# Page-masked multi-head attention between two mixture-of-experts feed-forward passes

A Trainium2 kernel in raw Bass, and a series of changes to it. Each change is traced through the code, then its result is given.

The kernel runs a mixture-of-experts feed-forward, an attention layer with rotary positions and a page mask, and the same feed-forward again, on 2048 rows of width 128. The queries and keys are split into three bfloat16 pieces and stacked in `packed`, so that one matmul yields the score together with the shift and the mask. Before the softmax, a loop of `NG` = 4 rounds finds each row's maximum: the sync engine fills `packed`, the tensor engine computes 64 blocks of score rows, in turn in the two halves of PSUM, the vector engine reduces them into `top`, the tensor engine transposes `top` into bank 0, and the vector engine negates it into `topT`, which the sync engine stores to `shift_dram`. In the feed-forward, the scalar and vector engines scale the expert outputs into `prod`, and the vector engine and the Pool engine add them through `pair` and `quad`. Semaphores written by hand order everything between engines, and some of them get opening increments that stand for a round before the first.

## The inputs

The reference program's inputs, by name, type and shape:

~~~text
L0_attn_x: float32 [1, 2048, 128]
L0_attn_wq: float32 [128, 128]
L0_attn_w_down: float32 [128, 64]
L0_attn_wk_up: float32 [64, 128]
L0_attn_wv_up: float32 [64, 128]
L0_attn_wo: float32 [128, 128]
L0_ffn_in_proj_w: float32 [384, 128]
L0_ffn_in_proj_b: float32 [384]
L0_ffn_out_proj_w: float32 [128, 128]
L0_ffn_out_proj_b: float32 [128]
L0_ffn_ln1_g: float32 [128]
L0_ffn_ln1_b: float32 [128]
L0_ffn_ln2_g: float32 [128]
L0_ffn_ln2_b: float32 [128]
L0_ffn_wg: float32 [128, 8]
L0_ffn_w1: float32 [8, 128, 512]
L0_ffn_b1: float32 [8, 512]
L0_ffn_w2: float32 [8, 512, 128]
L0_ffn_b2: float32 [8, 128]
~~~

## The kernel

This version passes the check below. Parts that the changes do not touch are left out, as marked.

~~~python
from contextlib import ExitStack
import numpy as np
import concourse.bass as bass
from concourse import mybir
from concourse.alu_op_type import AluOpType as ALU
ACT = mybir.ActivationFunctionType
AX = mybir.AxisListType.X
F32 = mybir.dt.float32
BF16 = mybir.dt.bfloat16
P = 128
D = 128
S = 2048
T = S // P
G = 4
GT = T // G
GW = GT * P
E = 8
FF = 512
FC = FF // P
CAP = S // E
H = 16
HD = D // H
NG = 4
GH = H // NG
PAGE = 32
PAGES = S // PAGE
EPS = 1e-5
SCALE = float(HD) ** -0.5
MASKED = -1e30
Q_PIECE = (0, 0, 0, 1, 1, 2)
K_PIECE = (0, 1, 2, 0, 1, 0)
SHIFT_ROW = len(Q_PIECE) * HD
MASK_ROW = P - PAGES
VC = 32
def score_banks():
    banks = []
    for c in range(G):
        for j in range(GT * c):
            banks += [[(h, j, GW * c, GW, 0)] for h in range(GH)]
        j, q = GT * c, GW * c
        banks += [[(h, j, q, 4 * P, 0)] for h in range(GH)]
        banks += [[(h, j + 1, q + P, 3 * P, 0), (h, j + 3, q + 3 * P, P, 3 * P)] for h in range(GH)]
        banks += [[(h, j + 2, q + 2 * P, 2 * P, 0), (h + 1, j + 2, q + 2 * P, 2 * P, 2 * P)]
                  for h in range(0, GH, 2)]
    return banks
BANKS = score_banks()
SETS = 2
NE = SETS * len(BANKS) // 2
NB = SETS * len(BANKS) // 4
EB = 3
PB = 4
OB = 2
LAG = 2
assert len(BANKS) % 4 == 0 and NB % PB == 0
def chunk_of(block):
    return block[2] // GW
def previous_exp(n):
    return n - EB if n >= EB else max(m for m in range(NE) if m % EB == n % EB) - NE
def build(nc, a, out):
    with ExitStack() as ctx:
        def sb(name, shape, dt=F32):
            return ctx.enter_context(nc.sbuf_tensor(name, shape, dt))
        def sem(name):
            return ctx.enter_context(nc.semaphore(name))
        ps = ctx.enter_context(nc.psum_tensor("ps", [P, 8, 512], F32))
# ... lines 66 to 100 left out
        def rows(k):
            return arena[:, S * k:S * (k + 1)].rearrange("p (t d) -> p t d", d=D)
# ... lines 103 to 136 left out
        piece_dram = nc.dram_tensor("piece_dram", [2, 3, H, HD, S], BF16).ap()
        shift_dram = nc.dram_tensor("shift_dram", [H, S], F32).ap()
        shift3_dram = nc.dram_tensor("shift3_dram", [3, H, S], BF16).ap()
# ... lines 140 to 156 left out
        v_mm, v_ready, v_staged, piece_out = (sem(n) for n in ("v_mm", "v_ready", "v_staged", "piece_out"))
        max_in, max_mm, max_read, top_mm, top_ready, top_out = (sem(n) for n in
            ("max_in", "max_mm", "max_read", "top_mm", "top_ready", "top_out"))
        shift_in, shift_ready, shift_out = (sem(n) for n in ("shift_in", "shift_ready", "shift_out"))
        score_mm, exp_done, pv_done = sem("score_mm"), sem("exp_done"), sem("pv_done")
        o_copied, o_turned, den_ready, o_read = (sem(n) for n in ("o_copied", "o_turned", "den_ready", "o_read"))
        out_mm, stored = sem("out_mm"), sem("stored")
        block = ctx.enter_context(nc.Block())
        def norm_no(n, k):
            return 4 * n + k
        def turn_no(n, k):
            return 4 * n + k
        def cols(g):
            return slice(GW * g, GW * (g + 1))
        def bank_tiles(b):
            return ps[:, b, :].rearrange("p (t d) -> p t d", d=D)
        def rows_of(v, n=GT):
            return v.unsqueeze(1).to_broadcast([P, n, D])
        SMALL = 5
        PACK_DMAS = len(Q_PIECE) + len(K_PIECE)
        @block.sync
        def _(sp):
            for g in range(G):
                sp.dma_start(x_tm[:, GT * g:GT * (g + 1), :],
                             a["x"][cols(g), :].rearrange("(t p) d -> p t d", p=P)).then_inc(x_in[g], 16)
            for dst, src in ((ident[:], a["ident"]), (tri_bf[:], a["tri"].bitcast(BF16)), (tile_is[:], a["tile_is"]),
                             (rank[:], a["rank"].partition_broadcast(P)),
                             (fold[:, 12416:13440], a["e_is"].partition_broadcast(P))):
                sp.dma_start(dst, src).then_inc(const_in, 16)
            for dst, src in ((wv, a["wv"]), (woT, a["woT"]), (bv, a["bv"]), (ob_rep, a["ob"].partition_broadcast(P)),
                             (g1c[:], a["g1c"]), (lnb[:], a["lnb"].partition_broadcast(P)), (wg[:], a["wg"])):
                sp.dma_start(dst, src).then_inc(mha_in, 16)
            sp.dma_start(b1_t, a["b1_t"]).then_inc(fold_in, 16)
            for t in range(T):
                sp.dma_start(b2_rep[E * t:E * (t + 1), :], a["b2"]).then_inc(fold_in, 16)
            for e in range(E):
                sp.dma_start(w1T[:, e, :, :], a["w1T"][e].rearrange("(p c) d -> p c d", c=FC)).then_inc(w_in[e], 16)
                sp.dma_start(w2[:, e, :, :], a["w2"][e].rearrange("(p c) d -> p c d", c=FC)).then_inc(w_in[e], 16)
            for dst, src in ((wqo[:, 0, :], a["wq"]), (wqo[:, 1, :], a["wo"]), (wdu[:, 0, :], a["w_downT"]),
                             (wdu[:, 1, :], a["wk_up"]), (wdu[:, 2, :], a["wv_up"])):
                sp.dma_start(dst, src).then_inc(att_in, 16)
            for i, dst in enumerate((cos, sin)):
                for h in range(H):
                    sp.dma_start(dst[HD * h:HD * (h + 1), :], a["rope"][i]).then_inc(rope_in, 16)
            sp.wait_ge(prep_mm, PREP_MM)
            sp.wait_ge(prep_dve, PREP_DVE)
            for s in range(SETS):
                for side in range(2):
                    for h in range(GH):
                        sp.dma_start(packed[SHIFT_ROW:P, s, side, h, :], a["template"][side].bitcast(BF16)).then_inc(template_in, 16)
            for g in range(G):
                for side in range(2):
                    sp.wait_ge(low_piece, 2 * g + side + 1)
                    dst = piece_dram[side, :, :, :, cols(g)].rearrange("k h d n -> (h d) k n")
                    sp.dma_start(dst, piece[:, side, :, cols(g)]).then_inc(piece_out, 16)
            sp.wait_ge(piece_out, 16 * 2 * G)
            sp.wait_ge(template_in, 16 * SETS * 2 * GH)
            def load_packed(s, first_head, done):
                for side, pieces in enumerate((Q_PIECE, K_PIECE)):
                    for b, k in enumerate(pieces):
                        src = piece_dram[side, k, bass.ds(first_head, GH), :, :].rearrange("h d n -> d h n")
                        sp.dma_start(packed[HD * b:HD * (b + 1), s, side, :, :], src).then_inc(done, 16)
            sp.sem_inc(top_out, 16)
            with sp.Fori(0, NG) as g:
                sp.wait_ge(top_mm, g + 1)
                load_packed(0, g * GH, max_in)
                sp.wait_ge(top_ready, g + 2)
                dst = shift_dram[bass.ds(g * GH, GH), :].rearrange("h (t p) -> (h t) p", p=P)
                sp.dma_start(dst, topT[:, :]).then_inc(top_out, 16)
            sp.wait_ge(top_out, 16 + 16 * NG)
            sp.dma_start(shift, shift_dram[:, :]).then_inc(shift_in, 16)
            sp.wait_ge(shift_ready, 4)
            sp.dma_start(shift3_dram.rearrange("k h n -> h k n"), shift3).then_inc(shift_out, 16)
            sp.wait_ge(shift_out, 16)
            for g in range(NG):
                if g >= SETS:
                    sp.wait_ge(score_mm, (g - SETS + 1) * NE // SETS)
                load_packed(g % SETS, g * GH, packed_in[g % SETS])
                sp.dma_start(packed[SHIFT_ROW:SHIFT_ROW + 3, g % SETS, 0, :, :],
                             shift3_dram[:, GH * g:GH * (g + 1), :]).then_inc(packed_in[g % SETS], 16)
            for g in range(G):
# ... lines 238 to 242 left out
        def _(pool):
            def ln_rsqrt(no, g):
                pool.wait_ge(ln_stats, G * no + g + 1)
                pool.tensor_scalar(var_eps[:, GT * g:GT * (g + 1)], mv[:, GT * g:GT * (g + 1), 1], EPS, None, ALU.add).then_inc(ln_var, 1)
                pool.wait_ge(ln_var, G * no + g + 1)
                pool.tensor_tensor(rstd[:, GT * g:GT * (g + 1)], var_eps[:, GT * g:GT * (g + 1)], neg_half[:],
                                   ALU.pow).then_inc(ln_rstd, 1)
            pool.memset(neg_half[:], -0.5).then_inc(prep_pool, 1)
            pool.wait_ge(prep_pool, 1)
            for g in range(G):
                ln_rsqrt(norm_no(0, 0), g)
            pool.wait_ge(mha_in, 16 * 7)
            pool.tensor_scalar(lnb[:, 2:4, :], lnb[:, 2:4, :], 0.5, None, ALU.mult).then_inc(prep_pool, 1)
            pool.wait_ge(const_in, 16 * SMALL)
            pool.wait_ge(fold_in, 16 * (1 + T))
            for c in range(FC):
                pool.tensor_tensor(b1_only[:, c, :, :, :].rearrange("p e t f -> p e (t f)"),
                                   b1_t[:, c, :].unsqueeze(2).to_broadcast([P, E, T * E]),
                                   e_is.rearrange("p e t f -> p e (t f)"), ALU.mult).then_inc(prep_pool, 1)
            def feed_forward(n):
                if n:
                    for g in range(G):
                        ln_rsqrt(norm_no(n, 0), g)
                pool.wait_ge(prep_pool, 2)
                for g in range(G):
                    t = slice(GT * g, GT * (g + 1))
                    if n == 0:
                        pool.wait_ge(x_in[g], 16)
                    pool.tensor_tensor(xb[:, t, :], x_tm[:, t, :], rows_of(lnb[:, 3, :]), ALU.add).then_inc(xb_ready, 1)
                for g in range(G):
                    ln_rsqrt(norm_no(n, 1), g)
                for g in range(G):
                    t = slice(GT * g, GT * (g + 1))
                    pool.wait_ge(normed, G * (3 * n + 1) + g + 1)
                    pool.tensor_tensor(y1[:, t, :], y[:, t, :], rows_of(lnb[:, 0, :]), ALU.mult).then_inc(y1_ready, 1)
                    pool.wait_ge(y1_ready, 2 * (G * n + g) + 1)
                    pool.tensor_tensor(y1[:, t, :], y1[:, t, :], rows_of(lnb[:, 1, :]), ALU.add).then_inc(y1_ready, 1)
                if n == 0:
                    pool.wait_ge(prep_dve, 4)
                    pool.tensor_tensor(b12_big[:], b12[:].unsqueeze(1).to_broadcast([P, T, D]),
                                       tile_is[:].unsqueeze(2).to_broadcast([P, T, D]), ALU.mult).then_inc(prep_pool, 1)
                for t in range(T):
                    k = T * n + t
                    pool.wait_ge(pair_ready, k + 1)
                    if t >= 2:
                        pool.wait_ge(z_ready, k - 1)
                    q = quad[:, t % 2, :]
                    pool.tensor_tensor(q, pair[:, t % 2, 0:2 * D], pair[:, t % 2, 2 * D:4 * D],
                                       ALU.add).then_inc(quad_ready, 1)
                    pool.wait_ge(quad_ready, 2 * k + 1)
                    pool.tensor_tensor(q[:, 0:D], q[:, 0:D], q[:, D:2 * D], ALU.add).then_inc(quad_ready, 1)
                    pool.wait_ge(quad_ready, 2 * k + 2)
                    if t % GT == 0:
                        pool.wait_ge(bias_read, G * n + t // GT + 1)
                    pool.tensor_tensor(y[:, t, :], q[:, 0:D], y1[:, t, :], ALU.add).then_inc(z_ready, 1)
                    if t >= 5 and t % GT == 1:
                        ln_rsqrt(norm_no(n, 2), t // GT - 1)
                ln_rsqrt(norm_no(n, 2), G - 1)
# ... lines 301 to 304 left out
            for w in range(2 * G):
# ... lines 306 to 308 left out
                pool.tensor_tensor(rope[:, w % 2, 2, :], rope[:, w % 2, 0, :], rope[:, w % 2, 1, :],
                                   ALU.add).then_inc(rotated, 1)
            pool.wait_ge(v_ready, G)
            pool.wait_ge(v_staged, 1)
# ... lines 313 to 320 left out
        def _(act):
            def copy_turned(no, g, bank, dst):
                act.wait_ge(turned, G * no + g + 1)
                nc.scalar.activation(dst[:, cols(g)], ps[:, bank, :], ACT.Copy).then_inc(copied, 1)
            def feed_forward(n):
                for g in range(G):
                    copy_turned(turn_no(n, 0), g, g % 2, xT)
                if n == 0:
                    act.wait_ge(mha_in, 16 * 7)
                for g in range(G):
                    act.wait_ge(turned, G * turn_no(n, 1) + g + 1)
                    nc.scalar.activation(y1T[:, cols(g)], ps[:, 4 + g % 2, :], ACT.Identity,
                                         bias=g1c[:, 1:2], scale=g1c[:, 0:1]).then_inc(copied, 1)
                act.wait_ge(logit_sub, n + 1)
                nc.scalar.activation(expo, logit, ACT.Exp).then_inc(exp_ready, 1)
                if n == 0:
                    for b in range(2):
                        act.wait_ge(prep_mm, 3 + b)
                        nc.scalar.activation(w12[:, 512 * b:512 * (b + 1)], ps[:, b, :], ACT.Copy).then_inc(prep_act, 1)
                act.wait_ge(coef_mm, n + 1)
                nc.scalar.activation(coefT[:], ps[:, 2, 0:P], ACT.Copy).then_inc(coefT_ready, 1)
                for t in range(T):
                    k = T * n + t
                    act.wait_ge(expert_mm, k + 1)
                    act.wait_ge(coef_ready, n + 1)
                    if t >= 2:
                        act.wait_ge(pair_ready, k - 1)
                    for e in range(E // 2, E):
                        ins = nc.scalar.activation(prod[:, t % 2, D * e:D * (e + 1)],
                                                   ps[:, 2 * (t % 3) + 1, D * (e - E // 2):D * (e - E // 2 + 1)],
                                                   ACT.Copy, scale=coef[:, t, e:e + 1])
                    ins.then_inc(high_ready, 1)
            feed_forward(0)
            for g in range(G):
# ... lines 355 to 380 left out
        def _(dve):
            def ln_stats_of(no, g, src):
                for t in range(GT * g, GT * (g + 1)):
                    ins = dve.bn_stats(stats[:, t, :], src[:, t, :])
                ins.then_inc(ln_part, 1)
                dve.wait_ge(ln_part, G * no + g + 1)
                for t in range(GT * g, GT * (g + 1)):
                    ins = dve.bn_aggr(mv[:, t, :], stats[:, t, :])
                ins.then_inc(ln_stats, 1)
            def normalise(no, turn, g, src, dst):
                dve.wait_ge(ln_stats, G * no + g + 1)
                dve.wait_ge(ln_rstd, G * no + g + 1)
                for t in range(GT * g, GT * (g + 1)):
                    ins = dve.tensor_scalar(dst[:, t, :], src[:, t, :], mv[:, t, 0:1], rstd[:, t:t + 1],
                                            ALU.subtract, ALU.mult)
                ins.then_inc(normed, 1)
                assert turn is not None
            def feed_forward(n):
# ... lines 399 to 406 left out
                if n == 0:
                    dve.wait_ge(mha_in, 16 * 7)
                    dve.tensor_copy(bv_rep, bv.to_broadcast([P, D])).then_inc(prep_dve, 1)
                    dve.wait_ge(const_in, 16 * SMALL)
                    dve.wait_ge(prep_mm, 2)
                    dve.tensor_tensor(w_mha[:], ps[:, 7, 0:D], ident[:], ALU.add).then_inc(prep_dve, 1)
                    dve.tensor_tensor(b_mha[:], ps[:, 7, D:2 * D], ob_rep, ALU.add).then_inc(prep_dve, 1)
                    dve.wait_ge(prep_dve, 3)
                for g in range(G):
                    t = slice(GT * g, GT * (g + 1))
                    dve.wait_ge(mha_mm, G * n + g + 1)
                    dve.tensor_tensor(y[:, t, :], bank_tiles(2 + g % 2), rows_of(b_mha[:]), ALU.add).then_inc(mha_read, 1)
                    dve.wait_ge(mha_read, G * n + g + 1)
                    ln_stats_of(norm_no(n, 1), g, y)
# ... lines 421 to 423 left out
                def over_experts(v):
                    return v.unsqueeze(2).to_broadcast([P, T, E])
                dve.wait_ge(logit_mm, G * n + G)
                dve.tensor_reduce(row_max[:], lg, AX, ALU.max).then_inc(route, 1)
                dve.wait_ge(route, 5 * n + 1)
                dve.tensor_tensor(logit, lg, over_experts(row_max[:]), ALU.subtract).then_inc(logit_sub, 1)
                if n == 0:
                    dve.wait_ge(prep_mm, 5)
                    dve.tensor_tensor(b12[:], ps[:, 3, 0:D], b2_rep, ALU.add).then_inc(prep_dve, 1)
                    dve.wait_ge(prep_mm, 6)
                    dve.tensor_copy(wkv[:].rearrange("p a d -> p (a d)"), ps[:, 4, 0:2 * D]).then_inc(prep_dve, 1)
                dve.wait_ge(exp_ready, n + 1)
                dve.tensor_reduce(row_sum[:], expo, AX, ALU.add).then_inc(route, 1)
                dve.scalar_tensor_tensor(ranked, expo, 1.0, rank[:], ALU.is_ge, ALU.mult).then_inc(route, 1)
                dve.wait_ge(route, 5 * n + 3)
                dve.reciprocal(gate[:], row_sum[:]).then_inc(route, 1)
# ... lines 440 to 442 left out
                                  ALU.is_equal).then_inc(pick_ready, 1)
                dve.tensor_tensor(pick[:], ranked, over_experts(row_pick[:]), ALU.is_equal).then_inc(pick_ready, 1)
                dve.wait_ge(place_mm, n + 1)
                dve.wait_ge(pick_ready, 2 * n + 2)
                place = ps[:, 7, 0:T * E].rearrange("p (t e) -> p t e", e=E)
                dve.scalar_tensor_tensor(pick[:], place, float(CAP), pick[:], ALU.is_le, ALU.mult).then_inc(z_part, 1)
                dve.wait_ge(z_part, 1 + n * (1 + G))
                dve.tensor_tensor(coef, pick[:], over_experts(gate[:]), ALU.mult).then_inc(coef_ready, 1)
                dve.wait_ge(coef_ready, n + 1)
                def sum_pair(t):
                    k = T * n + t
                    dve.wait_ge(high_ready, k + 1)
                    dve.wait_ge(low_ready, k + 1)
                    if t >= 2:
                        dve.wait_ge(quad_ready, 2 * (k - 2) + 1)
                    dve.tensor_tensor(pair[:, t % 2, :], prod[:, t % 2, 0:4 * D], prod[:, t % 2, 4 * D:8 * D],
                                      ALU.add).then_inc(pair_ready, 1)
                def stats_z(g):
                    dve.wait_ge(z_ready, T * n + GT * (g + 1))
                    ln_stats_of(norm_no(n, 2), g, y)
                def finish(g):
                    for t in range(GT * g, GT * (g + 1)):
                        ins = dve.scalar_tensor_tensor(y[:, t, :], y[:, t, :], mv[:, t, 0:1], lnb[:, 2, :],
                                                       ALU.subtract, ALU.mult)
                    ins.then_inc(z_part, 1)
                    dve.wait_ge(z_part, n * (1 + G) + 1 + g + 1)
                    dve.wait_ge(ln_rstd, G * norm_no(n, 2) + g + 1)
                    dve.wait_ge(xb_ready, G * n + g + 1)
                    for t in range(GT * g, GT * (g + 1)):
                        ins = dve.scalar_tensor_tensor(x_tm[:, t, :], y[:, t, :], rstd[:, t:t + 1], xb[:, t, :],
                                                       ALU.mult, ALU.add)
                    ins.then_inc(x_new, 1)
                for t in range(T):
                    k, g = T * n + t, t // GT
                    if t % GT == 0:
                        dve.wait_ge(bias_mm, G * n + g + 1)
                        dve.wait_ge(y1_ready, 2 * (G * n + g) + 2)
                        tt = slice(t, t + GT)
                        dve.tensor_tensor(y1[:, tt, :], y1[:, tt, :], bank_tiles(6 + g % 2), ALU.add).then_inc(bias_read, 1)
                    dve.wait_ge(expert_mm, k + 1)
                    if t >= 2:
                        dve.wait_ge(pair_ready, k - 1)
                    dve.tensor_tensor(prod[:, t % 2, 0:4 * D].rearrange("p (e d) -> p e d", d=D),
                                      ps[:, 2 * (t % 3), :].rearrange("p (e d) -> p e d", d=D),
                                      coef[:, t, 0:E // 2].unsqueeze(2).to_broadcast([P, E // 2, D]),
                                      ALU.mult).then_inc(low_ready, 1)
                    if t >= 1:
                        sum_pair(t - 1)
                    if t >= 5 and t % GT == 1:
                        stats_z(g - 1)
                    if t >= 7 and t % GT == 3:
                        finish(g - 1)
                sum_pair(T - 1)
                stats_z(G - 1)
                dve.wait_ge(ln_stats, G * norm_no(n, 2) + G)
                finish(G - 1)
            feed_forward(0)
            for g in range(G):
                dve.wait_ge(x_new, g + 1)
                ln_stats_of(norm_no(0, 3), g, x_tm)
            for g in range(G):
                normalise(norm_no(0, 3), 2, g, x_tm, xn)
            dve.wait_ge(att_in, 16 * 5)
            for k, w in enumerate((wqo[:, 0, :], wkv[:, 0, :])):
                even_odd = w.rearrange("p (n two) -> p n two", two=2)
                to = wsw[:, k, :].rearrange("p (n two) -> p n two", two=2)
                dve.tensor_scalar(to[:, :, 0], even_odd[:, :, 1], -1.0, None, ALU.mult).then_inc(prep_dve, 1)
                dve.tensor_copy(to[:, :, 1], even_odd[:, :, 0]).then_inc(prep_dve, 1)
            dve.wait_ge(rope_in, 16 * 2 * H)
            for w in range(2 * G + 2):
                if w < 2 * G:
                    g, side = w // 2, w % 2
                    dve.wait_ge(proj_mm, w + 1)
                    if w >= 2:
                        dve.wait_ge(rotated, w - 1)
                    for k, table in enumerate((cos, sin)):
                        dve.tensor_tensor(rope[:, w % 2, k, :], ps[:, 4 * (g % 2) + 2 * side + k, :],
                                          table[:, cols(g)], ALU.mult).then_inc(rope_part, 1)
                if 1 <= w <= 2 * G:
                    v = w - 1
                    dve.wait_ge(high_piece, v + 1)
                    if v >= 2:
                        dve.wait_ge(low_piece, v - 1)
                    dve.tensor_tensor(rope[:, v % 2, 3, :], rope[:, v % 2, 2, :], piece[:, v % 2, 0, cols(v // 2)],
                                      ALU.subtract).then_inc(rest_ready, 1)
                if w >= 2:
                    v = w - 2
                    dve.wait_ge(mid_piece, v + 1)
                    dve.tensor_tensor(piece[:, v % 2, 2, cols(v // 2)], rope[:, v % 2, 3, :],
                                      piece[:, v % 2, 1, cols(v // 2)], ALU.subtract).then_inc(low_piece, 1)
            dve.memset(top[:, GH * T:P], 0.0).then_inc(max_read, 2)
            dve.sem_inc(top_ready, 1)
            with dve.Fori(0, NG) as gg:
                for m in range(GH * T):
                    t = m % T
                    dve.wait_ge(max_mm, gg * (GH * T) + m + 1)
                    flat = ps[:, 4 * (m % 2):4 * (m % 2) + 4, :].rearrange("p b n -> p (b n)")
                    dve.tensor_reduce(top[:, m:m + 1], flat[:, 0:P * (t + 1)], AX, ALU.max).then_inc(max_read, 1)
                dve.wait_ge(top_mm, gg + 2)
                dve.wait_ge(top_out, gg * 16 + 16)
                dve.tensor_scalar(topT[:], ps[0:GH * T, 0, 0:P], -1.0, None, ALU.mult).then_inc(top_ready, 1)
            dve.wait_ge(shift_in, 16)
            dve.tensor_copy(shift3[:, 0, :], shift).then_inc(shift_ready, 1)
            dve.wait_ge(shift_ready, 1)
            dve.tensor_tensor(shift_rest, shift, shift3[:, 0, :], ALU.subtract).then_inc(shift_ready, 1)
            dve.wait_ge(shift_ready, 2)
            dve.tensor_copy(shift3[:, 1, :], shift_rest).then_inc(shift_ready, 1)
            dve.wait_ge(shift_ready, 3)
            dve.tensor_tensor(shift3[:, 2, :], shift_rest, shift3[:, 1, :], ALU.subtract).then_inc(shift_ready, 1)
            dve.sem_inc(o_read, OB)
            with dve.Fori(0, NG // SETS) as i:
                for s in range(SETS):
                    for c in range(G):
# ... lines 556 to 562 left out
                        dve.wait_ge(den_ready, no + 1)
                        dst = attn_tm[:, GT * c:GT * (c + 1), bass.ds(i * (SETS * GH * HD) + s * GH * HD, GH * HD)]
                        dve.tensor_tensor(dst.rearrange("p t (h d) -> p t h d", d=HD), turned_o[:, :, :, 0:HD],
                                          den[:, b, :, :].unsqueeze(3).to_broadcast([P, GT, GH, HD]),
                                          ALU.mult).then_inc(o_read, 1)
            for g in range(G):
                t = slice(GT * g, GT * (g + 1))
                dve.wait_ge(out_mm, g + 1)
                dve.tensor_tensor(x_tm[:, t, :], x_tm[:, t, :], bank_tiles(2 + g % 2), ALU.add).then_inc(x_new, 1)
            feed_forward(1)
        @block.tensor
        def _(pe):
            def turn(no, g, bank, src, free=None):
                pe.wait_ge(normed, G * (no - (no > 3)) + g + 1)
                if g >= 2:
                    pe.wait_ge(copied, G * no + g - 1)
                for k in range(GT):
                    ins = pe.transpose(ps[:, bank, P * k:P * (k + 1)], src[:, GT * g + k, :], ident[:])
                ins.then_inc(turned, 1)
            def by_tile(bank, g, lhs, rhs, done):
                for k in range(GT):
                    n = P * (GT * g + k)
                    ins = pe.matmul(ps[:, bank, D * k:D * (k + 1)], lhs[:, n:n + P], rhs, start=True, stop=True)
                ins.then_inc(done, 1)
            def feed_forward(n):
# ... lines 588 to 639 left out
                pe.wait_ge(coef_ready, n + 1)
                pe.transpose(ps[:, 2, 0:P], coef.rearrange("p t e -> p (t e)"), ident[:]).then_inc(coef_mm, 1)
                pe.wait_ge(coefT_ready, n + 1)
                if n == 0:
# ... lines 644 to 646 left out
                for t in range(T):
# ... lines 648 to 655 left out
                    if t >= 3:
                        pe.wait_ge(low_ready, k - 2)
                        pe.wait_ge(high_ready, k - 2)
                    for b in range(2):
                        ins = pe.matmul(ps[:, 2 * (t % 3) + b, :], y1T[:, P * t:P * (t + 1)],
# ... lines 661 to 666 left out
            for w in range(2 * G):
                g, side = w // 2, w % 2
                pe.wait_ge(copied, G * 2 + (g + 1 if g == 0 else G))
                if g >= 2:
                    pe.wait_ge(rope_part, 2 * (w - 4) + 2)
                for k, lhs in enumerate(((wqo[:, 0, :], wsw[:, 0, :]), (wkv[:, 0, :], wsw[:, 1, :]))[side]):
                    ins = pe.matmul(ps[:, 4 * (g % 2) + 2 * side + k, :], lhs, xT[:, cols(g)], start=True, stop=True)
                ins.then_inc(proj_mm, 1)
            pe.wait_ge(rope_part, 2 * 6)
            for g in range(G):
                by_tile(g, g, xT, wkv[:, 1, :], v_mm)
            pe.wait_ge(v_ready, G)
            pe.wait_ge(rope_part, 2 * 2 * G)
            pe.sem_inc(top_mm, 1)
            with pe.Fori(0, NG) as gg:
                pe.wait_ge(max_in, gg * (16 * PACK_DMAS) + 16 * PACK_DMAS)
                pe.wait_ge(top_ready, gg + 1)
                for m in range(GH * T):
                    h, t = m // T, m % T
                    pe.wait_ge(max_read, gg * (GH * T) + m + 1)
                    for n in range(0, P * (t + 1), 512):
                        w = min(512, P * (t + 1) - n)
                        ins = pe.matmul(ps[:, 4 * (m % 2) + n // 512, 0:w], packed[:, 0, 0, h, P * t:P * (t + 1)],
                                        packed[:, 0, 1, h, n:n + w], start=True, stop=True)
                    ins.then_inc(max_mm, 1)
                pe.wait_ge(max_read, gg * (GH * T) + GH * T + 2)
                pe.transpose(ps[:, 0, 0:P], top[:], ident[:]).then_inc(top_mm, 1)
            pe.wait_ge(top_ready, 1 + NG)
            pe.sem_inc(pv_done, PB)
            with pe.Fori(0, NG // SETS) as i:
                def scores(n):
                    s, first = n // (NE // SETS), 2 * (n % (NE // SETS))
                    if first == 0:
                        pe.wait_ge(packed_in[s], i * (16 * (PACK_DMAS + 1)) + 16 * (PACK_DMAS + 1))
                    pe.wait_ge(exp_done, i * NE + (EB + previous_exp(n) + 1))
                    for b in range(2):
                        for h, j, q, w, col in BANKS[first + b]:
                            ins = pe.matmul(ps[:, 2 * (n % EB) + b, col:col + w], packed[:, s, 1, h, P * j:P * (j + 1)],
                                            packed[:, s, 0, h, q:q + w], start=True, stop=True)
                    ins.then_inc(score_mm, 1)
                def values(m):
# ... lines 708 to 721 left out
                def turn_output(k):
                    pe.wait_ge(o_copied, i * (SETS * G) + k + 1)
                    for j in range(GT):
                        ins = pe.transpose(ps[:, 6 + k % G % OB, P * j:P * (j + 1)], o_sb[:, k % OB, P * j:P * (j + 1)], ident[:])
                    ins.then_inc(o_turned, 1)
                turning = {min(s * (NB // SETS) + CHUNK_END[c] + LAG, NB - 1): s * G + c for s in range(SETS) for c in range(G)}
                scores(0)
                scores(1)
                for m in range(NB):
# ... lines 731 to 734 left out
                    if m in turning:
                        turn_output(turning[m])
            pe.wait_ge(o_read, OB + NG * G)
            for g in range(G + 1):
                if g < G:
                    if g >= 2:
                        pe.wait_ge(copied, G * 3 + g - 1)
                    for k in range(GT):
                        ins = pe.transpose(ps[:, g % 2, P * k:P * (k + 1)], attn_tm[:, GT * g + k, :], ident[:])
                    ins.then_inc(turned, 1)
                if g >= 1:
                    pe.wait_ge(copied, G * 3 + g)
                    if g >= 3:
                        pe.wait_ge(x_new, G + g - 2)
                    by_tile(2 + (g - 1) % 2, g - 1, oT, wqo[:, 1, :], out_mm)
            feed_forward(1)
PREP_MM, PREP_DVE = 6, 5
CHUNK_END = [max(n for n, bank in enumerate(BANKS) if chunk_of(bank[0]) == c) // 4 for c in range(G)]
def bf16_bits(x):
    return (x.astype(np.float32).view(np.uint32) >> 16).astype(np.uint16)
def constants():
    inv = 1.0 / 10000.0 ** (np.arange(0, HD, 2, dtype=np.float32) / HD)
    ang = np.outer(np.arange(S, dtype=np.float32), inv)
    rope = np.stack([np.cos(ang), np.sin(ang)]).astype(np.float32)
    rope = np.ascontiguousarray(np.repeat(rope.transpose(0, 2, 1), 2, axis=1))
    te = np.arange(P)
    page = np.arange(S) // PAGE
    q_side = np.zeros((P - SHIFT_ROW, S))
    k_side = np.zeros((P - SHIFT_ROW, S))
    k_side[0:3] = 1
    rel = MASK_ROW - SHIFT_ROW
    q_side[rel:] = np.arange(PAGES)[:, None] > page[None, :]
    k_side[rel:] = np.where(np.arange(PAGES)[:, None] == page[None, :], MASKED, 0.0)
    return {
        "ident": np.eye(P, dtype=np.float32),
        "tri": bf16_bits(np.stack([np.triu(np.ones((P, P))), np.ones((P, P))], axis=1)),
        "tile_is": (te[:, None] // E == np.arange(T)[None, :]).astype(np.float32),
        "rank": np.tile(E - np.arange(E, dtype=np.float32), T),
        "e_is": np.ascontiguousarray(np.broadcast_to((np.arange(E)[:, None, None] == np.arange(E)[None, None, :]),
                                                     (E, T, E)).astype(np.float32)).reshape(-1),
        "rope": rope,
        "template": bf16_bits(np.stack([q_side, k_side])),
    }
def kernel(**inputs):
    import concourse.bacc as _bacc
    from concourse.bass_utils import run_bass_kernel_spmd as _run
    v = {k: np.asarray(x) for k, x in inputs.items()}
    arrays = {
        "x": v["L0_attn_x"].reshape(S, D),
        "wv": v["L0_ffn_in_proj_w"][2 * D:3 * D], "bv": v["L0_ffn_in_proj_b"][2 * D:3 * D].reshape(D, 1),
        "woT": v["L0_ffn_out_proj_w"].T, "ob": v["L0_ffn_out_proj_b"],
        "g1c": np.stack([v["L0_ffn_ln1_g"], v["L0_ffn_ln1_b"]], axis=1),
        "lnb": np.stack([v["L0_ffn_ln1_g"], v["L0_ffn_ln1_b"], v["L0_ffn_ln2_g"], v["L0_ffn_ln2_b"]]),
        "wg": v["L0_ffn_wg"], "w1T": v["L0_ffn_w1"].transpose(0, 2, 1), "w2": v["L0_ffn_w2"],
        "b1_t": v["L0_ffn_b1"].reshape(E, P, FC).transpose(1, 2, 0), "b2": v["L0_ffn_b2"],
        "wq": v["L0_attn_wq"], "wo": v["L0_attn_wo"], "w_downT": v["L0_attn_w_down"].T,
        "wk_up": v["L0_attn_wk_up"], "wv_up": v["L0_attn_wv_up"],
    }
    arrays.update(constants())
    arrays = {k: np.ascontiguousarray(x) for k, x in arrays.items()}
    nc = _bacc.Bacc("TRN2", target_bir_lowering=False, num_devices=1)
    a = {k: nc.dram_tensor(f"in_{k}", x.shape, mybir.dt.from_np(x.dtype), kind="ExternalInput").ap()
         for k, x in arrays.items()}
    out = nc.dram_tensor("out_rows", (S, D), F32, kind="ExternalOutput").ap()
    build(nc, a, out)
    r = _run(nc, [{f"in_{k}": x for k, x in arrays.items()}], core_ids=[0])
    return r.results[0]["out_rows"].reshape(1, S, D)
~~~

## The check

Each version is built for the chip and then run in the instruction-level simulator with its race detector on. The run must end, and the outputs must be finite and agree with the reference within bounds. A version can fail by a data race (a PSUM bank conflict among them), a semaphore race, a deadlock, NaN or inf, wrong values, a read of memory that it has not written, or a refusal by the build. The simulator fills memory that was never written with NaN and refuses most reads of bytes that still belong to an earlier tile.

## Change 1, to the kernel above

~~~diff
--- before.py
+++ after.py
@@ -216,14 +216,13 @@
                     for b, k in enumerate(pieces):
                         src = piece_dram[side, k, bass.ds(first_head, GH), :, :].rearrange("h d n -> d h n")
                         sp.dma_start(packed[HD * b:HD * (b + 1), s, side, :, :], src).then_inc(done, 16)
-            sp.sem_inc(top_out, 16)
             with sp.Fori(0, NG) as g:
-                sp.wait_ge(top_mm, g + 1)
+                sp.wait_ge(top_mm, g)
                 load_packed(0, g * GH, max_in)
-                sp.wait_ge(top_ready, g + 2)
+                sp.wait_ge(top_ready, g + 1)
                 dst = shift_dram[bass.ds(g * GH, GH), :].rearrange("h (t p) -> (h t) p", p=P)
                 sp.dma_start(dst, topT[:, :]).then_inc(top_out, 16)
-            sp.wait_ge(top_out, 16 + 16 * NG)
+            sp.wait_ge(top_out, 16 * NG)
             sp.dma_start(shift, shift_dram[:, :]).then_inc(shift_in, 16)
             sp.wait_ge(shift_ready, 4)
             sp.dma_start(shift3_dram.rearrange("k h n -> h k n"), shift3).then_inc(shift_out, 16)
~~~

The change removes the sync engine's opening increment of `top_out` and lowers by one round the counts that this engine waits for on `top_mm`, `top_ready` and `top_out`. Two things are to be checked: whether `wait_ge(top_ready, g + 1)` holds each DMA out of `topT` until that round's `topT` is written, and whether `wait_ge(top_mm, g)` holds `load_packed` until the tensor engine has finished with `packed`.

`topT` is written by `dve.tensor_scalar(topT[:], ...)`, which adds 1 to `top_ready` in each round. Ahead of its loop the vector engine has already executed `dve.sem_inc(top_ready, 1)`. In round 0 the sync engine now asks for a `top_ready` of 1, and that opening increment alone meets it.

The write of `topT` stands behind `dve.wait_ge(top_out, gg * 16 + 16)`, which is 16 in round 0. With `sp.sem_inc(top_out, 16)` deleted, those 16 come from the DMA out of `topT` itself. The first DMA therefore reads `topT` before its first write is allowed, and takes bytes that were never written.

The tensor engine still executes `pe.sem_inc(top_mm, 1)`, so at `g` = 1 `wait_ge(top_mm, g)` is met without round 0's transpose, and `load_packed` may overwrite `packed` under round 0's matmuls. That is a second fault. The sync engine issues round 0's `sp.dma_start(dst, topT[:, :])` before it reaches that wait, so the unwritten `topT` is met first.

Verdict: it reads memory that it has not written, or goes out of bounds.

Result: the version read memory that it had not written, or went out of bounds.

~~~text
RuntimeError: Attempt to read data for sbuf tensor topT (id: 43) accessed memory that's uninitialized
~~~

## Change 2, to the kernel above

~~~diff
--- before.py
+++ after.py
@@ -179,7 +179,7 @@
             for g in range(G):
                 sp.dma_start(x_tm[:, GT * g:GT * (g + 1), :],
                              a["x"][cols(g), :].rearrange("(t p) d -> p t d", p=P)).then_inc(x_in[g], 16)
-            for dst, src in ((ident[:], a["ident"]), (tri_bf[:], a["tri"].bitcast(BF16)), (tile_is[:], a["tile_is"]),
+            for dst, src in ((ident[:], a["ident"]), (tri_bf[:], a["tri"]), (tile_is[:], a["tile_is"]),
                              (rank[:], a["rank"].partition_broadcast(P)),
                              (fold[:, 12416:13440], a["e_is"].partition_broadcast(P))):
                 sp.dma_start(dst, src).then_inc(const_in, 16)
@@ -203,7 +203,7 @@
             for s in range(SETS):
                 for side in range(2):
                     for h in range(GH):
-                        sp.dma_start(packed[SHIFT_ROW:P, s, side, h, :], a["template"][side].bitcast(BF16)).then_inc(template_in, 16)
+                        sp.dma_start(packed[SHIFT_ROW:P, s, side, h, :], a["template"][side]).then_inc(template_in, 16)
             for g in range(G):
                 for side in range(2):
                     sp.wait_ge(low_piece, 2 * g + side + 1)
@@ -216,14 +216,13 @@
                     for b, k in enumerate(pieces):
                         src = piece_dram[side, k, bass.ds(first_head, GH), :, :].rearrange("h d n -> d h n")
                         sp.dma_start(packed[HD * b:HD * (b + 1), s, side, :, :], src).then_inc(done, 16)
-            sp.sem_inc(top_out, 16)
             with sp.Fori(0, NG) as g:
-                sp.wait_ge(top_mm, g + 1)
+                sp.wait_ge(top_mm, g)
                 load_packed(0, g * GH, max_in)
-                sp.wait_ge(top_ready, g + 2)
+                sp.wait_ge(top_ready, g + 1)
                 dst = shift_dram[bass.ds(g * GH, GH), :].rearrange("h (t p) -> (h t) p", p=P)
                 sp.dma_start(dst, topT[:, :]).then_inc(top_out, 16)
-            sp.wait_ge(top_out, 16 + 16 * NG)
+            sp.wait_ge(top_out, 16 * NG)
             sp.dma_start(shift, shift_dram[:, :]).then_inc(shift_in, 16)
             sp.wait_ge(shift_ready, 4)
             sp.dma_start(shift3_dram.rearrange("k h n -> h k n"), shift3).then_inc(shift_out, 16)
@@ -531,15 +530,14 @@
                     dve.tensor_tensor(piece[:, v % 2, 2, cols(v // 2)], rope[:, v % 2, 3, :],
                                       piece[:, v % 2, 1, cols(v // 2)], ALU.subtract).then_inc(low_piece, 1)
             dve.memset(top[:, GH * T:P], 0.0).then_inc(max_read, 2)
-            dve.sem_inc(top_ready, 1)
             with dve.Fori(0, NG) as gg:
                 for m in range(GH * T):
                     t = m % T
                     dve.wait_ge(max_mm, gg * (GH * T) + m + 1)
                     flat = ps[:, 4 * (m % 2):4 * (m % 2) + 4, :].rearrange("p b n -> p (b n)")
                     dve.tensor_reduce(top[:, m:m + 1], flat[:, 0:P * (t + 1)], AX, ALU.max).then_inc(max_read, 1)
-                dve.wait_ge(top_mm, gg + 2)
-                dve.wait_ge(top_out, gg * 16 + 16)
+                dve.wait_ge(top_mm, gg + 1)
+                dve.wait_ge(top_out, gg * 16)
                 dve.tensor_scalar(topT[:], ps[0:GH * T, 0, 0:P], -1.0, None, ALU.mult).then_inc(top_ready, 1)
             dve.wait_ge(shift_in, 16)
             dve.tensor_copy(shift3[:, 0, :], shift).then_inc(shift_ready, 1)
@@ -677,10 +675,9 @@
                 by_tile(g, g, xT, wkv[:, 1, :], v_mm)
             pe.wait_ge(v_ready, G)
             pe.wait_ge(rope_part, 2 * 2 * G)
-            pe.sem_inc(top_mm, 1)
             with pe.Fori(0, NG) as gg:
                 pe.wait_ge(max_in, gg * (16 * PACK_DMAS) + 16 * PACK_DMAS)
-                pe.wait_ge(top_ready, gg + 1)
+                pe.wait_ge(top_ready, gg)
                 for m in range(GH * T):
                     h, t = m // T, m % T
                     pe.wait_ge(max_read, gg * (GH * T) + m + 1)
@@ -691,7 +688,7 @@
                     ins.then_inc(max_mm, 1)
                 pe.wait_ge(max_read, gg * (GH * T) + GH * T + 2)
                 pe.transpose(ps[:, 0, 0:P], top[:], ident[:]).then_inc(top_mm, 1)
-            pe.wait_ge(top_ready, 1 + NG)
+            pe.wait_ge(top_ready, NG)
             pe.sem_inc(pv_done, PB)
             with pe.Fori(0, NG // SETS) as i:
                 def scores(n):
@@ -750,30 +747,30 @@
             feed_forward(1)
 PREP_MM, PREP_DVE = 6, 5
 CHUNK_END = [max(n for n, bank in enumerate(BANKS) if chunk_of(bank[0]) == c) // 4 for c in range(G)]
-def bf16_bits(x):
-    return (x.astype(np.float32).view(np.uint32) >> 16).astype(np.uint16)
 def constants():
+    import ml_dtypes
+    bf16 = ml_dtypes.bfloat16
     inv = 1.0 / 10000.0 ** (np.arange(0, HD, 2, dtype=np.float32) / HD)
     ang = np.outer(np.arange(S, dtype=np.float32), inv)
     rope = np.stack([np.cos(ang), np.sin(ang)]).astype(np.float32)
     rope = np.ascontiguousarray(np.repeat(rope.transpose(0, 2, 1), 2, axis=1))
     te = np.arange(P)
     page = np.arange(S) // PAGE
-    q_side = np.zeros((P - SHIFT_ROW, S))
-    k_side = np.zeros((P - SHIFT_ROW, S))
+    q_side = np.zeros((P - SHIFT_ROW, S), bf16)
+    k_side = np.zeros((P - SHIFT_ROW, S), bf16)
     k_side[0:3] = 1
     rel = MASK_ROW - SHIFT_ROW
     q_side[rel:] = np.arange(PAGES)[:, None] > page[None, :]
     k_side[rel:] = np.where(np.arange(PAGES)[:, None] == page[None, :], MASKED, 0.0)
     return {
         "ident": np.eye(P, dtype=np.float32),
-        "tri": bf16_bits(np.stack([np.triu(np.ones((P, P))), np.ones((P, P))], axis=1)),
+        "tri": np.stack([np.triu(np.ones((P, P))), np.ones((P, P))], axis=1).astype(bf16),
         "tile_is": (te[:, None] // E == np.arange(T)[None, :]).astype(np.float32),
         "rank": np.tile(E - np.arange(E, dtype=np.float32), T),
         "e_is": np.ascontiguousarray(np.broadcast_to((np.arange(E)[:, None, None] == np.arange(E)[None, None, :]),
                                                      (E, T, E)).astype(np.float32)).reshape(-1),
         "rope": rope,
-        "template": bf16_bits(np.stack([q_side, k_side])),
+        "template": np.stack([q_side, k_side]),
     }
 def kernel(**inputs):
     import concourse.bacc as _bacc
~~~

The change drops the opening increments of `top_out`, `top_ready` and `top_mm`, lowers the waits on them by one round, and builds `tri` and `template` as bfloat16 on the host. Two things are to be checked: whether every lowered wait still names the event that guards `packed`, `top`, `topT` or `ps`, and whether `tri_bf` and `packed` receive the intended bfloat16 values without the bitcasts.

`top_mm` now rises once per round, on the transpose after the round's matmuls. Matmuls complete in program order (the Trainium skill, "TensorE: Matmul & The Clock Gate"), so `sp.wait_ge(top_mm, g)` puts `load_packed` behind every matmul of round g - 1, and `dve.wait_ge(top_mm, gg + 1)` puts the read of bank 0 behind its transpose. The next round rewrites `top` after a `max_mm` from matmuls issued behind that transpose. In round 0, where the sync engine's wait asks for 0, `load_packed` stands behind the waits on `piece_out` and `template_in`.

`top_ready` rises once per `topT`: g + 1 releases the DMA of round g, and `gg` tells the tensor engine that bank 0 was read; in round 0, where it asks for 0, the waits on `rope_part`, `v_ready` and a `max_read` of 1 still stand ahead of the first matmul. `top_out` reaches `gg * 16` when the DMA of round gg - 1 has landed, so `topT` may be rewritten; in round 0 it asks for 0. The final counts are 4 and 64.

`mybir.dt.from_np(x.dtype)` declares both inputs as bfloat16, the type the bitcasts gave, so the DMAs copy without a cast. Zeros and ones are exact, and `MASKED` stays near -1e30 under either rounding.

Verdict: it passes the check.

Result: the version passed the check.

## Change 3, on top of change 2

~~~diff
--- before.py
+++ after.py
@@ -536,8 +536,8 @@
                     dve.wait_ge(max_mm, gg * (GH * T) + m + 1)
                     flat = ps[:, 4 * (m % 2):4 * (m % 2) + 4, :].rearrange("p b n -> p (b n)")
                     dve.tensor_reduce(top[:, m:m + 1], flat[:, 0:P * (t + 1)], AX, ALU.max).then_inc(max_read, 1)
-                dve.wait_ge(top_mm, gg + 1)
-                dve.wait_ge(top_out, gg * 16)
+                dve.wait_ge(top_mm, gg + 2)
+                dve.wait_ge(top_out, gg * 16 + 16)
                 dve.tensor_scalar(topT[:], ps[0:GH * T, 0, 0:P], -1.0, None, ALU.mult).then_inc(top_ready, 1)
             dve.wait_ge(shift_in, 16)
             dve.tensor_copy(shift3[:, 0, :], shift).then_inc(shift_ready, 1)
@@ -675,9 +675,10 @@
                 by_tile(g, g, xT, wkv[:, 1, :], v_mm)
             pe.wait_ge(v_ready, G)
             pe.wait_ge(rope_part, 2 * 2 * G)
+            pe.sem_inc(top_mm, 1)
             with pe.Fori(0, NG) as gg:
                 pe.wait_ge(max_in, gg * (16 * PACK_DMAS) + 16 * PACK_DMAS)
-                pe.wait_ge(top_ready, gg)
+                pe.wait_ge(top_ready, gg + 1)
                 for m in range(GH * T):
                     h, t = m // T, m % T
                     pe.wait_ge(max_read, gg * (GH * T) + m + 1)
~~~

The change raises by one round the vector engine's waits on `top_mm` and `top_out` and the tensor engine's looped wait on `top_ready`, and adds an opening increment of `top_mm`. Two things are to be checked: whether the first-round waits on `top_ready` and `top_out` have increments that can meet them, and whether the sync engine's `wait_ge(top_mm, g)` keeps `load_packed` behind the matmuls reading `packed`.

`top_ready` rises on `dve.tensor_scalar(topT[:], ...)`, at the end of each vector round; the version it starts from dropped the opening increments of `top_ready` and `top_out`, and this diff adds one for `top_mm` only. In round 0 the tensor engine now waits for a `top_ready` of 1 before its first matmul. The vector engine reaches `tensor_scalar` after 64 reductions, and the first of these waits for a `max_mm` of 1, which that first matmul group would give. Each waits for the other. The sync engine issues `load_packed` for round 0 and then stops at its own wait for a `top_ready` of 1.

The `top_out` of 16 wanted in round 0 is a second circle, since its increments come from the DMA behind that same `top_ready`. It stands after the 64 reductions, so it is not reached.

`pe.sem_inc(top_mm, 1)` alone would also meet `wait_ge(top_mm, g)` at `g` = 1, without round 0's transpose, but round 0's wait for a `top_ready` of 1 would still hold the next `load_packed` behind round 0's matmuls. The sync engine never leaves round 0, so that wait is not reached and the deadlock stands.

Verdict: it deadlocks.

Result: the version deadlocked.

~~~text
DeadlockException: Deadlock detected!
simulate(): machine quiescent with 18 timeline(s) still parked — deadlock:
  core 0 I-2332: parked on SemWait { wait: SyncWait { sync_type: semaphore, id: 166, ant_name: Some("max_mm"), wait_mode: sem_ge_reg, wait_value: None, wait_reg: Some("DVE_tmp_2329") }, receive_overhead_ns: 7 }
  core 0 I-2334: parked on DeviceAcquire { device: Engine { engine: DVE, component: WAIT_STAGE }, role: OTHER, parts: DeviceParts { mask: 65535, mode: 0 } }
  core 0 I-5285: parked on SemWait { wait: SyncWait { sync_type: semaphore, id: 169, ant_name: Some("top_ready"), wait_mode: sem_ge_reg, wait_value: None, wait_reg: Some("SP_tmp_218") }, receive_overhead_ns: 0 }
[cut]
~~~
